# A change to a kernel

A Trainium2 kernel in raw Bass. Each change is traced through the code before it is run; then its result is given, and at the end why.

## The inputs

From the reference program:

~~~python
kernel_name = 'mk_conv_seq_d1_conv_nchw256_22ac59'
~~~

The reference program's inputs, by name, type and shape:

~~~text
x: float32 [8, 256, 56, 56]
L0_conv_xq_w: float32 [512, 128]
L0_conv_xq_b: float32 [512]
L0_conv_xk_w: float32 [512, 128]
L0_conv_xk_b: float32 [512]
L0_conv_xv_w: float32 [512, 128]
L0_conv_xv_b: float32 [512]
L0_conv_xp_w: float32 [128, 512]
L0_conv_xp_b: float32 [128]
L0_conv_rel_x: float32 [4, 3136]
L0_conv_yq_w: float32 [512, 128]
L0_conv_yq_b: float32 [512]
L0_conv_yk_w: float32 [512, 128]
L0_conv_yk_b: float32 [512]
L0_conv_yv_w: float32 [512, 128]
L0_conv_yv_b: float32 [512]
L0_conv_yp_w: float32 [128, 512]
L0_conv_yp_b: float32 [128]
L0_conv_rel_y: float32 [4, 3136]
L0_conv_cp_w: float32 [256, 256]
L0_conv_cp_b: float32 [256]
L0_conv_m1_w: float32 [512, 256]
L0_conv_m1_b: float32 [512]
L0_conv_m2_w: float32 [256, 512]
L0_conv_m2_b: float32 [256]
L0_conv_ls1: float32 [256, 1, 1]
L0_conv_ls2: float32 [256, 1, 1]
~~~

## The kernel

This version passes the check below. Parts that the changes do not touch are left out, as marked.

~~~python
from contextlib import ExitStack
import concourse.bass as bass
from concourse import mybir
F32 = mybir.dt.float32
F32R = mybir.dt.float32r
ALU = mybir.AluOpType
ACT = mybir.ActivationFunctionType
AX_X = mybir.AxisListType.X
P = 128
B, DIM, L = 8, 256, 56
HW = L * L
NH = 4
HALF = DIM // 2
HD = DIM // 2
SCALE = float(HD) ** -0.5
T = DIM // P
FT = 2 * DIM // P
SEQ = 4
BLK = 2 * SEQ * L
STEPS_IMG = L // (2 * SEQ)
STEPS = B * STEPS_IMG
LQ = L // NH
PAD = 64
QW = 2 * SEQ * L
NCOL = 30
C_QB, C_VB, C_PB, C_CPB, C_M1B, C_M2B, C_LS1, C_LS2 = 0, 8, 16, 18, 20, 24, 26, 28
def axial_block_kernel(nc, x, wq, wk, wv, wpT, cpT, m1T, m2T, columns, ls_rows, rel_tiled, out):
    ctx = ExitStack()
    with ctx:
        def sb(name, shape, dt=F32):
            return ctx.enter_context(nc.sbuf_tensor(name, shape, dt))
        def bank(name):
            return ctx.enter_context(nc.psum_tensor(name, [P, 512], F32))
        def sem(name):
            return ctx.enter_context(nc.semaphore(name))
        ident = sb("ident", [P, P])
        cols = sb("cols", [P, NCOL])
# ... lines 38 to 44 left out
        cp_w = sb("cp_w", [P, T, DIM])
        m1_hi = sb("m1_hi", [P, T, 2 * DIM], F32R)
        m1_lo = sb("m1_lo", [P, T, 2 * DIM], F32R)
        m2_w = sb("m2_w", [P, FT, DIM])
        m2_hi = sb("m2_hi", [P, FT, DIM], F32R)
        m2_lo = sb("m2_lo", [P, FT, DIM], F32R)
        cp_bias = sb("cp_bias", [P, T])
        m2_bias = sb("m2_bias", [P, T])
# ... lines 53 to 67 left out
        ax = sb("ax", [P, HW])
        ay = sb("ay", [P, 2 * HW])
        x_tail = sb("x_tail", [P, T, BLK])
        cp_in = sb("cp_in", [P, T, BLK])
        net = sb("net", [P, T, BLK])
        net_hi = sb("net_hi", [P, T, BLK], F32R)
        net_lo = sb("net_lo", [P, T, BLK], F32R)
        hid = sb("hid", [P, FT, BLK])
        hid_hi = sb("hid_hi", [P, FT, BLK], F32R)
        hid_lo = sb("hid_lo", [P, FT, BLK], F32R)
# ... lines 78 to 87 left out
        ps_mlp = [bank("ps_mlp0"), bank("ps_mlp1")]
# ... lines 89 to 93 left out
        ident_made = sem("ident_made")
# ... lines 95 to 99 left out
        tail_loaded = sem("tail_loaded")
        stored = sem("stored")
# ... lines 102 to 122 left out
        o_out = sem("o_out")
        cpin_made = sem("cpin_made")
        cp_done = sem("cp_done")
        net_made = sem("net_made")
        nethi_made = sem("nethi_made")
        netlo_made = sem("netlo_made")
        m1_done = sem("m1_done")
        hid_made = sem("hid_made")
        hidhi_made = sem("hidhi_made")
        hidlo_made = sem("hidlo_made")
        m2_done = sem("m2_done")
        out_made = sem("out_made")
        x_v = x
        out_v = out
        def chunk_of(ap, c, t0, nt):
            src = ap[bass.ds(c // STEPS_IMG, 1), t0 * P:(t0 + nt) * P, bass.ds((c % STEPS_IMG) * BLK, BLK)]
            return src.rearrange("b (t p) n -> p (b t) n", p=P)
        def y_block(buf, s):
            v = buf[:, :].rearrange("p (a h w) -> p a w h", a=2, h=L)
            img, q = s // STEPS_IMG, s % STEPS_IMG
            return v[:, bass.ds(img % 2, 1), bass.ds(q * 2 * SEQ, 2 * SEQ), :].rearrange("p a w h -> p (a w) h")
        block = ctx.enter_context(nc.Block())
        @block.sync
        def _(sp):
            for b in range(T):
                for w, src in enumerate((wq, wk, wv, wpT)):
                    sp.dma_start(stage[:, b, w], src[b].rearrange("(h d) c -> d h c", d=P)).then_inc(weights_in, 16)
            sp.dma_start(st_cp, cpT.rearrange("(t p) o -> p t o", p=P)).then_inc(weights_in, 16)
            sp.dma_start(st_m1, m1T.rearrange("(t p) o -> p t o", p=P)).then_inc(weights_in, 16)
            sp.dma_start(st_m2, m2T.rearrange("(t p) o -> p t o", p=P)).then_inc(weights_in, 16)
            for q in range(STEPS_IMG):
                sp.dma_start(y_image[:, q * BLK:(q + 1) * BLK], chunk_of(x_v, q, 1, 1)[:, 0, :]).then_inc(y_loaded, 16)
            sp.dma_start(x_raw[:, :], chunk_of(x_v, 0, 0, 1)[:, 0, :]).then_inc(x_loaded, 16)
            def load_y(s):
                sp.wait_ge(xpad_made, 2 * s + 2)
                sp.wait_ge(xlo_made, 2 * s + 2)
                n = s + STEPS_IMG
                at = (n // STEPS_IMG) % 2 * HW + n % STEPS_IMG * BLK
                sp.dma_start(y_image[:, bass.ds(at, BLK)], chunk_of(x_v, n, 1, 1)[:, 0, :]).then_inc(y_loaded, 16)
            def load_x(s):
                sp.wait_ge(xpad_made, 2 * s - 1)
                sp.wait_ge(xlo_made, 2 * s - 1)
                sp.dma_start(x_raw[:, :], chunk_of(x_v, s, 0, 1)[:, 0, :]).then_inc(x_loaded, 16)
            def load_tail(c):
                sp.dma_start(x_tail[:, :, :], chunk_of(x_v, c, 0, T)).then_inc(tail_loaded, 16)
            def step(s, y=False, xr=False, tail=False, more=False):
                c = s - STEPS_IMG
                if y:
                    load_y(s)
                if more:
                    sp.wait_ge(net_made, 2 * c + 2)
                    load_tail(c + 1)
                if xr:
                    load_x(s + 2)
                if tail:
                    sp.wait_ge(out_made, 2 * c + 4)
                    sp.dma_start(chunk_of(out_v, c, 0, T), net[:, :, :]).then_inc(stored, 16)
            load_x(1)
            with sp.Fori(0, STEPS_IMG) as s:
                step(s, y=True, xr=True)
            load_tail(0)
            with sp.Fori(STEPS_IMG, STEPS - STEPS_IMG) as s:
                step(s, y=True, xr=True, tail=True, more=True)
            with sp.Fori(STEPS - STEPS_IMG, STEPS - 2) as s:
                step(s, xr=True, tail=True, more=True)
            with sp.Fori(STEPS - 2, STEPS + STEPS_IMG - 1) as s:
                step(s, tail=True, more=True)
            step(STEPS + STEPS_IMG - 1, tail=True)
            sp.wait_ge(stored, 16 * (STEPS + 1))
        @block.tensor
        def _(pe):
# ... lines 194 to 220 left out
            def three(ps, w_hi, w_lo, a_hi, a_lo, first, last):
                mm(ps, w_lo, a_hi, start=first, stop=False)
                mm(ps, w_hi, a_lo, start=False, stop=False)
                return mm(ps, w_hi, a_hi, start=False, stop=last)
# ... lines 225 to 235 left out
            def scores(g, blk, k):
                br, kk = k // 2, k % 2
                pe.wait_ge(u_out, 4 * blk + 4)
                if not isinstance(g, int) or g:
                    pe.wait_ge(added, g)
                for pair in range(2):
                    for hp in range(2):
                        for sq in range(2):
                            n = 4 * kk + 2 * pair + sq
                            at = ((pair * 2 + hp) * 2 + sq) * L
                            last = mm(ps_score[:, at:at + L],
                                      u[:, br, n, 2 * hp:2 * hp + 2, :].rearrange("p h i -> p (h i)"),
                                      x_pad[:, br, n, 0:L], start=True, stop=True)
                last.then_inc(s_done, 1)
# ... lines 250 to 257 left out
            def weigh(g, k, more):
                pe.wait_ge(pt_out, g + 2)
                pe.wait_ge(xt_out, g + 2 if more else g + 1)
                pe.wait_ge(z1_out, g + 1)
                pe.wait_ge(z0_out, g + 1)
                for pair in range(2):
                    for sq in range(2):
                        rows = slice(PAD * sq, PAD * sq + L)
                        last = mm(ps_z[sq][:, pair * NH * L:(pair + 1) * NH * L], x_t[rows, k % 2, pair, :],
                                  prob_t[rows, pair, :], start=True, stop=True)
                last.then_inc(z_done, 1)
            def queries(m, blk, h, bk, free):
                br = h[1]
                pe.wait_ge(xhi_made, blk + 1)
                pe.wait_ge(xlo_made, blk + 1)
                if free is not None:
                    pe.wait_ge(*free)
                three(ps_un[bk][:, 0:BLK], u_hi[:, br, h[0]], u_lo[:, br, h[0]], x_hi[:, br, :], x_lo[:, br, :],
                      True, True).then_inc(u_done, 1)
            def project(blk, br, g, bk, free):
                pe.wait_ge(z0_out, g + 2)
                pe.wait_ge(z1_out, g + 2)
                pe.wait_ge(*free)
                n = BLK // NH
                for h in range(NH):
                    for m in range(NH):
                        last = mm(ps_un[bk][:, h * n:(h + 1) * n], o_w[:, br, h, m],
                                  z[:, h, m].rearrange("p s i -> p (s i)"), start=(m == 0), stop=(m == NH - 1))
                last.then_inc(o_done, 1)
            def mlp(c, k):
                if k == 0:
                    for t in range(T):
                        pe.wait_ge(cpin_made, 2 * c + 2)
                        pe.wait_ge(out_made, 2 * c + 1 + t)
                        for i in range(T):
                            last = mm(ps_mlp[t][:, 0:BLK], cp_w[:, i, t * P:(t + 1) * P], cp_in[:, i, :],
                                      start=(i == 0), stop=(i == T - 1))
                        last.then_inc(cp_done, 1)
                if k == 2:
                    for t in range(FT):
                        pe.wait_ge(nethi_made, c + 1)
                        pe.wait_ge(netlo_made, c + 1)
                        if t < 2:
                            pe.wait_ge(net_made, 2 * c + 1 + t)
                        else:
                            pe.wait_ge(hid_made, 4 * c + t - 1)
                        for i in range(T):
                            last = three(ps_mlp[t % 2][:, 0:BLK], m1_hi[:, i, t * P:(t + 1) * P],
                                         m1_lo[:, i, t * P:(t + 1) * P], net_hi[:, i, :], net_lo[:, i, :],
                                         i == 0, i == T - 1)
                        last.then_inc(m1_done, 1)
                if k == 3:
                    for t in range(T):
                        pe.wait_ge(hidhi_made, c + 2)
                        pe.wait_ge(hidlo_made, 2 * c + 4)
                        pe.wait_ge(hid_made, 4 * c + 4)
                        for i in range(FT):
                            last = three(ps_mlp[t][:, 0:BLK], m2_hi[:, i, t * P:(t + 1) * P],
                                         m2_lo[:, i, t * P:(t + 1) * P], hid_hi[:, i, :], hid_lo[:, i, :],
                                         i == 0, i == FT - 1)
                        last.then_inc(m2_done, 1)
            jobs = [("u", 0), ("u", 1), ("u", 2), ("u", 3), ("o", 0), ("u", 4), ("u", 5), ("u", 6), ("u", 7), ("o", 1)]
            def freed(s, n, emitted):
                for j in range(n - 2, -1, -2):
                    kind, i = jobs[j]
                    if kind == "o":
                        return o_out, 2 * s + i + 3
                    if i in emitted:
                        return u_out, 8 * s + 6 + i + 1
                return (u_out, 8 * s + 6) if n == 0 or n == 1 and isinstance(s, int) and s == 0 else (o_out, 2 * s + 2)
            def step(s, tail, last=False):
                emitted = set()
                n = 0
                for k in range(4):
                    g = 4 * s + k
                    more = not (last and k == 3)
                    if more:
                        values_t(g + 1, (k + 1) % 4)
                    probs_t(g)
                    if more:
                        scores(g + 1, 2 * s + (k + 1) // 2, (k + 1) % 4)
                    weigh(g, k, more)
                    for hh in range(2):
                        if not (last and k > 0):
                            head = 2 * ((k + 3) % 2) + hh
                            blk = 2 * s + (k + 3) // 2
                            queries(None, blk, (head, (k + 3) // 2 % 2), n % 2, freed(s, n, emitted))
                            emitted.add(2 * k + hh)
                        n += 1
                    if tail:
                        mlp(s - STEPS_IMG, k)
                    if k % 2:
                        project(2 * s + k // 2, k // 2, g, n % 2, freed(s, n, emitted))
                        n += 1
# ... lines 352 to 357 left out
            with pe.Fori(STEPS_IMG, STEPS - 1) as s:
                step(s, True)
            step(STEPS - 1, True, last=True)
            with pe.Fori(STEPS, STEPS + STEPS_IMG) as s:
                for k in range(4):
                    mlp(s - STEPS_IMG, k)
        @block.scalar
        def _(act):
            act.dma_start(cols[:, :], columns).then_inc(rel_in, 16)
            for n in range(2):
                act.dma_start(ls_bc[:, n, :], ls_rows[n:n + 1, :].to_broadcast([P, DIM])).then_inc(rel_in, 16)
            act.wait_ge(rel_zeroed, 1)
            for b in range(T):
                for h in range(NH):
                    w = 2 * L - 1
                    src = rel_tiled[b, h, L - 1:L - 1 + L * (w - 1)].rearrange("(i j) -> i j", j=w - 1)[:, 0:L]
                    for sq in range(2):
                        act.dma_start(rel[PAD * (h % 2):PAD * (h % 2) + L, b, h // 2, sq, :], src).then_inc(rel_in, 16)
            for b in range(T):
                act.wait_ge(prep_mm, b + 1)
                nc.scalar.activation(u_hi[:, b].rearrange("p h c -> p (h c)"), ps_un[0][:, :], ACT.Copy,
                                     scale=SCALE).then_inc(prep_act, 1)
# ... lines 380 to 391 left out
            def exps(g):
                act.wait_ge(shifted, g + 1)
                if not isinstance(g, int) or g:
                    act.wait_ge(prob_made, g)
                nc.scalar.activation(expd[:, :], score[:, :], ACT.Exp).then_inc(exped, 1)
            def step(s, tail, last=False):
                n = 0
                c = s - STEPS_IMG
                for k in range(4):
                    g = 4 * s + k
                    act.wait_ge(pt_done, g + 1)
                    act.wait_ge(z_done, g + 1)
                    nc.scalar.activation(prob_t[:, :, :].rearrange("p a (h m i) -> p (a h) m i", m=NH, i=LQ),
                                         ps_pt[:, :].rearrange("p (n i m) -> p n m i", i=PAD // NH, m=NH)[:, :, :, 0:LQ],
                                         ACT.Copy).then_inc(pt_out, 1)
                    if not (last and k == 3):
                        exps(g + 1)
                    act.wait_ge(z_done, g + 2)
                    if k % 2 == 0:
                        act.wait_ge(o_done, 2 * s + k // 2 + 1)
                    take_z(nc.scalar, 1, k).then_inc(z1_out, 1)
                    for hh in range(2):
                        if not (last and k > 0):
                            bank_of[0] = n % 2
                            query_out(8 * s + 2 * k + 6 + hh, 2 * s + (k + 3) // 2, 2 * ((k + 3) % 2) + hh,
                                      (k + 3) // 2 % 2)
                        n += 1
                    n += k % 2
                    if tail:
                        mlp(c, k)
            def take_z(eng, sq, k):
                src = ps_z[sq][:, 0:2 * NH * L].rearrange("p (a n i) -> p a n i", a=2, i=LQ)
                dst = z[:, :, :, :, :].rearrange("p h m (q a s) i -> p q s a (h m) i", q=2, a=2)[:, k % 2, sq]
                return eng.activation(dst, src, ACT.Copy)
            def mlp(c, k):
                if k == 0:
                    act.wait_ge(net_made, 2 * c + 2)
                    act.wait_ge(m1_done, 4 * c + 4)
                    nc.scalar.activation(net_hi[:, :, :].rearrange("p t n -> p (t n)"),
                                         net[:, :, :].rearrange("p t n -> p (t n)"), ACT.Copy).then_inc(nethi_made, 1)
                if k == 2:
                    act.wait_ge(hidhi_made, c + 1)
                    act.wait_ge(hidlo_made, 2 * c + 2)
                    for t in range(FT):
                        act.wait_ge(m1_done, 4 * c + t + 5)
                        nc.scalar.activation(hid[:, t, :], ps_mlp[t % 2][:, 0:BLK], ACT.Gelu,
                                             bias=cols[:, C_M1B + t:C_M1B + t + 1]).then_inc(hid_made, 1)
            act.wait_ge(prep_dve, 19)
            act.wait_ge(pads_zeroed, 3)
            for m in range(6):
                query_out(m, m // 4, m % 4, m // 4)
# ... lines 443 to 445 left out
            with act.Fori(STEPS_IMG, STEPS - 1) as s:
                step(s, True)
            step(STEPS - 1, True, last=True)
            with act.Fori(STEPS, STEPS + STEPS_IMG) as s:
                for k in range(4):
                    mlp(s - STEPS_IMG, k)
        @block.vector
        def _(dve):
            nc.vector.memset(rel[:, :, :, :, :], 0.0).then_inc(rel_zeroed, 1)
# ... lines 455 to 460 left out
            for b in range(T):
# ... lines 462 to 464 left out
                nc.vector.scalar_tensor_tensor(out=u_lo[:, b].rearrange("p h c -> p (h c)"), in0=ps_un[0][:, :],
                                               scalar=SCALE, in1=u_hi[:, b].rearrange("p h c -> p (h c)").bitcast(F32),
                                               op0=ALU.mult, op1=ALU.subtract).then_inc(prep_dve, 1)
                for h in range(NH):
                    nc.vector.tensor_copy(o_w[:, b, h].rearrange("p m o -> p (m o)"), ps_o[h][:, :]).then_inc(prep_dve, 1)
# ... lines 470 to 485 left out
            nc.vector.tensor_tensor(m1_lo[:, :, :].rearrange("p t o -> p (t o)"), st_m1.rearrange("p t o -> p (t o)"),
                                    m1_hi[:, :, :].rearrange("p t o -> p (t o)").bitcast(F32),
                                    ALU.subtract).then_inc(prep_dve, 1)
            dve.wait_ge(prep_dve, 17)
            nc.vector.tensor_tensor(m2_lo[:, :, :].rearrange("p t o -> p (t o)"),
                                    m2_w[:, :, :].rearrange("p t o -> p (t o)"),
                                    m2_hi[:, :, :].rearrange("p t o -> p (t o)").bitcast(F32),
                                    ALU.subtract).then_inc(prep_dve, 1)
            dve.wait_ge(prep_dve, 19)
            dve.wait_ge(pads_zeroed, 3)
            dve.sem_inc(z0_out, 1)
            dve.sem_inc(o_out, 2)
            dve.sem_inc(hidhi_made, 1)
            dve.sem_inc(hidlo_made, 2)
            dve.sem_inc(out_made, 2)
            dve.sem_inc(stored, 16)
            def split_hi(blk, s, br):
                if br == 0:
                    dve.wait_ge(x_loaded, 16 * s + 16)
                    src = x_raw[:, :].rearrange("p (s i) -> p s i", i=L)
                else:
                    dve.wait_ge(y_loaded, 16 * STEPS_IMG * (s // STEPS_IMG + 1))
                    src = y_block(y_image, s)
                if not isinstance(blk, int) or blk >= 2:
                    dve.wait_ge(u_done, 4 * blk - 4)
                nc.vector.tensor_scalar(x_hi[:, br, :].rearrange("p (s i) -> p s i", i=L), src, 1.0, None,
                                        ALU.mult).then_inc(xhi_made, 1)
            def pad(blk, s, br):
                src = x_raw[:, :].rearrange("p (s i) -> p s i", i=L) if br == 0 else y_block(y_image, s)
                if not isinstance(blk, int) or blk >= 2:
                    dve.wait_ge(s_done, 2 * blk)
                    dve.wait_ge(xt_done, 2 * blk - 2)
                nc.vector.tensor_scalar(x_pad[:, br, :, 0:L], src, 1.0, None, ALU.mult).then_inc(xpad_made, 1)
# ... lines 519 to 547 left out
            def step(s, tail, last=False):
                c = s - STEPS_IMG
                for k in range(4):
                    g = 4 * s + k
                    more = not (last and k == 3)
                    if more:
                        values_out(g + 1, (k + 1) % 4)
                        softmax_a(g + 1, (k + 1) % 4)
                    dve.wait_ge(z_done, g + 2)
                    if k % 2 == 0:
                        dve.wait_ge(o_done, 2 * s + k // 2 + 1)
                    src = ps_z[0][:, 0:2 * NH * L].rearrange("p (a n i) -> p a n i", a=2, i=LQ)
                    dst = z[:, :, :, :, :].rearrange("p h m (q a s) i -> p q s a (h m) i", q=2, a=2)[:, k % 2, 0]
                    nc.vector.tensor_copy(dst, src).then_inc(z0_out, 1)
                    if more:
                        softmax_b(g + 1)
                    if not last:
                        if k % 2 == 0:
                            split_hi(2 * s + 2 + k // 2, s + 1, k // 2)
                        else:
                            pad(2 * s + 2 + k // 2, s + 1, k // 2)
                    if tail:
                        mlp(c, k)
                    if k % 2:
                        dve.wait_ge(o_done, 2 * s + k // 2 + 2)
                        if tail:
                            dve.wait_ge(cpin_made, 2 * c + 2)
                        src = ps_un[(4 if k == 1 else 9) % 2][:, 0:BLK].rearrange("p (n s i) -> p n s i", n=NH, i=LQ)
                        if k == 1:
                            dst = ax[:, bass.ds(s % STEPS_IMG * BLK, BLK)].rearrange("p (s n i) -> p n s i", n=NH, i=LQ)
                        else:
                            dst = y_block(ay, s).rearrange("p s (n i) -> p n s i", n=NH)
                        bias = o_bias[:, k // 2, :].unsqueeze(2).unsqueeze(3).to_broadcast([P, NH, 2 * SEQ, LQ])
                        nc.vector.tensor_tensor(dst, src, bias, ALU.add).then_inc(o_out, 1)
            def mlp(c, k):
                if k == 0:
                    for t in range(T):
                        dve.wait_ge(cp_done, 2 * c + t + 3)
                        dve.wait_ge(stored, 16 * c + 16)
                        dve.wait_ge(tail_loaded, 16 * c + 16)
                        nc.vector.scalar_tensor_tensor(out=net[:, t, :], in0=ps_mlp[t][:, 0:BLK],
                                                       scalar=cp_bias[:, t:t + 1], in1=x_tail[:, t, :],
                                                       op0=ALU.add, op1=ALU.add).then_inc(net_made, 1)
                if k == 3:
                    dve.wait_ge(hid_made, 4 * c + 4)
                    dve.wait_ge(m2_done, 2 * c + 2)
                    nc.vector.tensor_copy(hid_hi[:, :, :].rearrange("p t n -> p (t n)"),
                                          hid[:, :, :].rearrange("p t n -> p (t n)")).then_inc(hidhi_made, 1)
                    dve.wait_ge(hidhi_made, c + 2)
                    nc.vector.tensor_tensor(hid_lo[:, 0:2, :].rearrange("p t n -> p (t n)"),
                                            hid[:, 0:2, :].rearrange("p t n -> p (t n)"),
                                            hid_hi[:, 0:2, :].rearrange("p t n -> p (t n)").bitcast(F32),
                                            ALU.subtract).then_inc(hidlo_made, 1)
                    for t in range(T):
                        dve.wait_ge(m2_done, 2 * c + t + 3)
                        nc.vector.scalar_tensor_tensor(out=net[:, t, :], in0=ps_mlp[t][:, 0:BLK],
                                                       scalar=m2_bias[:, t:t + 1], in1=net[:, t, :],
                                                       op0=ALU.add, op1=ALU.add).then_inc(out_made, 1)
            for b in range(T):
                split_hi(b, 0, b)
                pad(b, 0, b)
# ... lines 609 to 613 left out
            with dve.Fori(STEPS_IMG, STEPS - 1) as s:
                step(s, True)
            step(STEPS - 1, True, last=True)
            with dve.Fori(STEPS, STEPS + STEPS_IMG) as s:
                for k in range(4):
                    mlp(s - STEPS_IMG, k)
        @block.gpsimd
        def _(pool):
            nc.gpsimd.memset(ident[:, :], 0.0).then_inc(ident_made, 1)
            pool.wait_ge(ident_made, 1)
            nc.gpsimd.affine_select(out=ident[:, :], in_=ident[:, :], compare_op=ALU.not_equal, fill=1.0, base=0,
                                    pattern=[[-1, P]], channel_multiplier=1).then_inc(ident_made, 1)
            pool.wait_ge(pads_zeroed, 3)
            def split_lo(blk, s, br):
                pool.wait_ge(xhi_made, blk + 1)
                pool.wait_ge(ident_made, 2)
                src = x_raw[:, :].rearrange("p (s i) -> p s i", i=L) if br == 0 else y_block(y_image, s)
                nc.gpsimd.tensor_tensor(x_lo[:, br, :].rearrange("p (s i) -> p s i", i=L), src,
                                        x_hi[:, br, :].rearrange("p (s i) -> p s i", i=L).bitcast(F32),
                                        ALU.subtract).then_inc(xlo_made, 1)
            def normalise(g):
                pool.wait_ge(inverted, g + 1)
                if not isinstance(g, int) or g:
                    pool.wait_ge(pt_done, g)
                nc.gpsimd.tensor_tensor(prob[:, :, 0:L], expd[:, :].rearrange("p (n j) -> p n j", j=L),
                                        row_rec[:, :].unsqueeze(2).to_broadcast([P, 8, L]),
                                        ALU.mult).then_inc(prob_made, 1)
            def mlp(c, k, s):
                if k == 0:
                    pool.wait_ge(tail_loaded, 16 * c + 16)
                    pool.wait_ge(o_out, 2 * s + 2 if s is not None else 2 * STEPS + 2)
                    pool.wait_ge(cp_done, 2 * c + 2)
                    pool.wait_ge(ident_made, 2)
                    at = c % STEPS_IMG * BLK
                    nc.gpsimd.tensor_tensor(cp_in[:, 0, :], ax[:, bass.ds(at, BLK)], x_tail[:, 0, :],
                                            ALU.add).then_inc(cpin_made, 1)
                    nc.gpsimd.tensor_tensor(cp_in[:, 1, :], ay[:, bass.ds(at + c // STEPS_IMG % 2 * HW, BLK)],
                                            x_tail[:, 1, :], ALU.add).then_inc(cpin_made, 1)
                if k == 1:
                    pool.wait_ge(nethi_made, c + 1)
                    pool.wait_ge(m1_done, 4 * c + 4)
                    nc.gpsimd.tensor_tensor(net_lo[:, :, :].rearrange("p t n -> p (t n)"),
                                            net[:, :, :].rearrange("p t n -> p (t n)"),
                                            net_hi[:, :, :].rearrange("p t n -> p (t n)").bitcast(F32),
                                            ALU.subtract).then_inc(netlo_made, 1)
                if k == 3:
                    pool.wait_ge(hidhi_made, c + 2)
                    nc.gpsimd.tensor_tensor(hid_lo[:, 2:4, :].rearrange("p t n -> p (t n)"),
                                            hid[:, 2:4, :].rearrange("p t n -> p (t n)"),
                                            hid_hi[:, 2:4, :].rearrange("p t n -> p (t n)").bitcast(F32),
                                            ALU.subtract).then_inc(hidlo_made, 1)
            def step(s, tail, last=False):
                for k in range(4):
                    if tail:
                        mlp(s - STEPS_IMG, k, s)
                    if not (last and k == 3):
                        normalise(4 * s + k + 1)
                    if not last and k % 2 == 0:
                        split_lo(2 * s + 2 + k // 2, s + 1, k // 2)
            for b in range(T):
                split_lo(b, 0, b)
            normalise(0)
            with pool.Fori(0, STEPS_IMG) as s:
                step(s, False)
            with pool.Fori(STEPS_IMG, STEPS - 1) as s:
                step(s, True)
            step(STEPS - 1, True, last=True)
            with pool.Fori(STEPS, STEPS + STEPS_IMG) as s:
                for k in range(4):
                    mlp(s - STEPS_IMG, k, None)
def kernel(**inputs):
    import numpy as np
    import concourse.bacc as bacc
    from concourse.bass_utils import run_bass_kernel_spmd
    p = {k.removeprefix("L0_conv_"): np.asarray(v) for k, v in inputs.items()}
    def columns(v):
        return v.reshape(-1, P).T
# ... lines 691 to 694 left out
    arrays = {
# ... lines 696 to 705 left out
        "rel_tiled": np.tile(rel_rows, (1, 1, L)),
# ... lines 707 to 709 left out
    args = [nc.dram_tensor(k, v.shape, mybir.dt.from_np(v.dtype), kind="ExternalInput").ap() for k, v in arrays.items()]
    o = nc.dram_tensor("out", (B, DIM, HW), F32, kind="ExternalOutput").ap()
# ... lines 712 to 715 left out
~~~

## The check

Each version is built for the chip and then run in the instruction-level simulator with its race detector on. The run must end, and the outputs must be finite and agree with the reference within bounds. A version can fail by a data race, a semaphore race, a deadlock, NaN or inf, wrong values, a read of memory that it has not written, or a refusal by the build. The simulator fills memory that was never written with NaN and refuses most reads of bytes that still belong to an earlier tile.

## Change 1, to the kernel above

~~~diff
--- before.py
+++ after.py
@@ -19,6 +19,7 @@
 BLK = 2 * SEQ * L
 STEPS_IMG = L // (2 * SEQ)
 STEPS = B * STEPS_IMG
+LAST = STEPS - STEPS_IMG
 LQ = L // NH
 PAD = 64
 QW = 2 * SEQ * L
@@ -69,7 +70,7 @@
         ay = sb("ay", [P, 2 * HW])
         x_tail = sb("x_tail", [P, T, BLK])
         cp_in = sb("cp_in", [P, T, BLK])
-        net = sb("net", [P, T, BLK])
+        nets = [sb("net0", [P, T, BLK]), sb("net1", [P, T, BLK])]
         net_hi = sb("net_hi", [P, T, BLK], F32R)
         net_lo = sb("net_lo", [P, T, BLK], F32R)
         hid = sb("hid", [P, FT, BLK])
@@ -176,7 +177,13 @@
                     load_x(s + 2)
                 if tail:
                     sp.wait_ge(out_made, 2 * c + 4)
-                    sp.dma_start(chunk_of(out_v, c, 0, T), net[:, :, :]).then_inc(stored, 16)
+                    sp.dma_start(chunk_of(out_v, c, 0, T), nets[0][:, :, :]).then_inc(stored, 16)
+            def last_image(c, buf, more=True):
+                if more:
+                    sp.wait_ge(net_made, 2 * c + 4)
+                    load_tail(c + 2)
+                sp.wait_ge(out_made, 2 * c + 4)
+                sp.dma_start(chunk_of(out_v, c, 0, T), nets[buf][:, :, :]).then_inc(stored, 16)
             load_x(1)
             with sp.Fori(0, STEPS_IMG) as s:
                 step(s, y=True, xr=True)
@@ -185,9 +192,16 @@
                 step(s, y=True, xr=True, tail=True, more=True)
             with sp.Fori(STEPS - STEPS_IMG, STEPS - 2) as s:
                 step(s, xr=True, tail=True, more=True)
-            with sp.Fori(STEPS - 2, STEPS + STEPS_IMG - 1) as s:
+            for s in range(STEPS - 2, STEPS):
                 step(s, tail=True, more=True)
-            step(STEPS + STEPS_IMG - 1, tail=True)
+            sp.wait_ge(net_made, 2 * LAST + 2)
+            load_tail(LAST + 1)
+            with sp.Fori(LAST, STEPS - 3, 2) as c:
+                last_image(c, 0)
+                last_image(c + 1, 1)
+            last_image(STEPS - 3, 0)
+            last_image(STEPS - 2, 1, more=False)
+            last_image(STEPS - 1, 0, more=False)
             sp.wait_ge(stored, 16 * (STEPS + 1))
         @block.tensor
         def _(pe):
@@ -284,38 +298,45 @@
                         last = mm(ps_un[bk][:, h * n:(h + 1) * n], o_w[:, br, h, m],
                                   z[:, h, m].rearrange("p s i -> p (s i)"), start=(m == 0), stop=(m == NH - 1))
                 last.then_inc(o_done, 1)
-            def mlp(c, k):
-                if k == 0:
-                    for t in range(T):
-                        pe.wait_ge(cpin_made, 2 * c + 2)
+            def compress(c, first=True):
+                for t in range(T):
+                    pe.wait_ge(cpin_made, 2 * c + 2)
+                    if first:
                         pe.wait_ge(out_made, 2 * c + 1 + t)
-                        for i in range(T):
-                            last = mm(ps_mlp[t][:, 0:BLK], cp_w[:, i, t * P:(t + 1) * P], cp_in[:, i, :],
-                                      start=(i == 0), stop=(i == T - 1))
-                        last.then_inc(cp_done, 1)
-                if k == 2:
-                    for t in range(FT):
-                        pe.wait_ge(nethi_made, c + 1)
-                        pe.wait_ge(netlo_made, c + 1)
-                        if t < 2:
-                            pe.wait_ge(net_made, 2 * c + 1 + t)
-                        else:
-                            pe.wait_ge(hid_made, 4 * c + t - 1)
-                        for i in range(T):
-                            last = three(ps_mlp[t % 2][:, 0:BLK], m1_hi[:, i, t * P:(t + 1) * P],
-                                         m1_lo[:, i, t * P:(t + 1) * P], net_hi[:, i, :], net_lo[:, i, :],
-                                         i == 0, i == T - 1)
-                        last.then_inc(m1_done, 1)
-                if k == 3:
-                    for t in range(T):
-                        pe.wait_ge(hidhi_made, c + 2)
-                        pe.wait_ge(hidlo_made, 2 * c + 4)
-                        pe.wait_ge(hid_made, 4 * c + 4)
-                        for i in range(FT):
-                            last = three(ps_mlp[t][:, 0:BLK], m2_hi[:, i, t * P:(t + 1) * P],
-                                         m2_lo[:, i, t * P:(t + 1) * P], hid_hi[:, i, :], hid_lo[:, i, :],
-                                         i == 0, i == FT - 1)
-                        last.then_inc(m2_done, 1)
+                    else:
+                        pe.wait_ge(hid_made, 4 * c - 1 + t)
+                    for i in range(T):
+                        last = mm(ps_mlp[t][:, 0:BLK], cp_w[:, i, t * P:(t + 1) * P], cp_in[:, i, :],
+                                  start=(i == 0), stop=(i == T - 1))
+                    last.then_inc(cp_done, 1)
+            def expand(c, t, first=True):
+                pe.wait_ge(nethi_made, c + 1)
+                pe.wait_ge(netlo_made, c + 1)
+                if t >= 2:
+                    pe.wait_ge(hid_made, 4 * c + t - 1)
+                elif first:
+                    pe.wait_ge(net_made, 2 * c + 1 + t)
+                else:
+                    pe.wait_ge(out_made, 2 * c + 1 + t)
+                for i in range(T):
+                    last = three(ps_mlp[t % 2][:, 0:BLK], m1_hi[:, i, t * P:(t + 1) * P],
+                                 m1_lo[:, i, t * P:(t + 1) * P], net_hi[:, i, :], net_lo[:, i, :],
+                                 i == 0, i == T - 1)
+                last.then_inc(m1_done, 1)
+            def contract(c, first=True):
+                for t in range(T):
+                    if first:
+                        pe.wait_ge(hid_made, 4 * c + 3 + t)
+                    else:
+                        pe.wait_ge(net_made, 2 * c + 3 + t)
+                    for i in range(FT):
+                        if t == 0 and i % 2 == 0:
+                            pe.wait_ge(hidhi_made, 2 * c + 3 + i // 2)
+                            pe.wait_ge(hidlo_made, 2 * c + 3 + i // 2)
+                        last = three(ps_mlp[t][:, 0:BLK], m2_hi[:, i, t * P:(t + 1) * P],
+                                     m2_lo[:, i, t * P:(t + 1) * P], hid_hi[:, i, :], hid_lo[:, i, :],
+                                     i == 0, i == FT - 1)
+                    last.then_inc(m2_done, 1)
             jobs = [("u", 0), ("u", 1), ("u", 2), ("u", 3), ("o", 0), ("u", 4), ("u", 5), ("u", 6), ("u", 7), ("o", 1)]
             def freed(s, n, emitted):
                 for j in range(n - 2, -1, -2):
@@ -337,6 +358,10 @@
                     if more:
                         scores(g + 1, 2 * s + (k + 1) // 2, (k + 1) % 4)
                     weigh(g, k, more)
+                    c = s - STEPS_IMG
+                    if tail and k == 1:
+                        expand(c, 0)
+                        expand(c, 1)
                     for hh in range(2):
                         if not (last and k > 0):
                             head = 2 * ((k + 3) % 2) + hh
@@ -344,8 +369,13 @@
                             queries(None, blk, (head, (k + 3) // 2 % 2), n % 2, freed(s, n, emitted))
                             emitted.add(2 * k + hh)
                         n += 1
-                    if tail:
-                        mlp(s - STEPS_IMG, k)
+                    if tail and k == 0:
+                        compress(c)
+                    if tail and k == 1:
+                        expand(c, 2)
+                        expand(c, 3)
+                    if tail and k == 3:
+                        contract(c)
                     if k % 2:
                         project(2 * s + k // 2, k // 2, g, n % 2, freed(s, n, emitted))
                         n += 1
@@ -358,9 +388,17 @@
             with pe.Fori(STEPS_IMG, STEPS - 1) as s:
                 step(s, True)
             step(STEPS - 1, True, last=True)
-            with pe.Fori(STEPS, STEPS + STEPS_IMG) as s:
-                for k in range(4):
-                    mlp(s - STEPS_IMG, k)
+            def last_image(c, more=True):
+                for t in range(FT):
+                    expand(c, t, first=isinstance(c, int) and c == LAST)
+                if more:
+                    compress(c + 1, first=False)
+                contract(c, first=not more)
+            compress(LAST)
+            last_image(LAST)
+            with pe.Fori(LAST + 1, STEPS - 1) as c:
+                last_image(c)
+            last_image(STEPS - 1, more=False)
         @block.scalar
         def _(act):
             act.dma_start(cols[:, :], columns).then_inc(rel_in, 16)
@@ -410,6 +448,9 @@
                     if k % 2 == 0:
                         act.wait_ge(o_done, 2 * s + k // 2 + 1)
                     take_z(nc.scalar, 1, k).then_inc(z1_out, 1)
+                    if tail and k == 1:
+                        hidden(c, 0)
+                        hidden(c, 1)
                     for hh in range(2):
                         if not (last and k > 0):
                             bank_of[0] = n % 2
@@ -417,25 +458,27 @@
                                       (k + 3) // 2 % 2)
                         n += 1
                     n += k % 2
-                    if tail:
-                        mlp(c, k)
+                    if tail and k == 0:
+                        split_net(c, 0)
+                    if tail and k == 1:
+                        hidden(c, 2)
+                        hidden(c, 3)
             def take_z(eng, sq, k):
                 src = ps_z[sq][:, 0:2 * NH * L].rearrange("p (a n i) -> p a n i", a=2, i=LQ)
                 dst = z[:, :, :, :, :].rearrange("p h m (q a s) i -> p q s a (h m) i", q=2, a=2)[:, k % 2, sq]
                 return eng.activation(dst, src, ACT.Copy)
-            def mlp(c, k):
-                if k == 0:
-                    act.wait_ge(net_made, 2 * c + 2)
-                    act.wait_ge(m1_done, 4 * c + 4)
-                    nc.scalar.activation(net_hi[:, :, :].rearrange("p t n -> p (t n)"),
-                                         net[:, :, :].rearrange("p t n -> p (t n)"), ACT.Copy).then_inc(nethi_made, 1)
-                if k == 2:
-                    act.wait_ge(hidhi_made, c + 1)
+            def split_net(c, buf):
+                act.wait_ge(net_made, 2 * c + 2)
+                act.wait_ge(m1_done, 4 * c + 4)
+                nc.scalar.activation(net_hi[:, :, :].rearrange("p t n -> p (t n)"),
+                                     nets[buf][:, :, :].rearrange("p t n -> p (t n)"), ACT.Copy).then_inc(nethi_made, 1)
+            def hidden(c, t):
+                if t == 0:
+                    act.wait_ge(hidhi_made, 2 * c + 2)
                     act.wait_ge(hidlo_made, 2 * c + 2)
-                    for t in range(FT):
-                        act.wait_ge(m1_done, 4 * c + t + 5)
-                        nc.scalar.activation(hid[:, t, :], ps_mlp[t % 2][:, 0:BLK], ACT.Gelu,
-                                             bias=cols[:, C_M1B + t:C_M1B + t + 1]).then_inc(hid_made, 1)
+                act.wait_ge(m1_done, 4 * c + t + 5)
+                nc.scalar.activation(hid[:, t, :], ps_mlp[t % 2][:, 0:BLK], ACT.Gelu,
+                                     bias=cols[:, C_M1B + t:C_M1B + t + 1]).then_inc(hid_made, 1)
             act.wait_ge(prep_dve, 19)
             act.wait_ge(pads_zeroed, 3)
             for m in range(6):
@@ -446,9 +489,16 @@
             with act.Fori(STEPS_IMG, STEPS - 1) as s:
                 step(s, True)
             step(STEPS - 1, True, last=True)
-            with act.Fori(STEPS, STEPS + STEPS_IMG) as s:
-                for k in range(4):
-                    mlp(s - STEPS_IMG, k)
+            def last_image(c, buf, more=True):
+                for t in range(FT):
+                    hidden(c, t)
+                if more:
+                    split_net(c + 1, 1 - buf)
+            split_net(LAST, 0)
+            with act.Fori(LAST, STEPS - 1, 2) as c:
+                last_image(c, 0)
+                last_image(c + 1, 1)
+            last_image(STEPS - 1, 0, more=False)
         @block.vector
         def _(dve):
             nc.vector.memset(rel[:, :, :, :, :], 0.0).then_inc(rel_zeroed, 1)
@@ -495,7 +545,7 @@
             dve.wait_ge(pads_zeroed, 3)
             dve.sem_inc(z0_out, 1)
             dve.sem_inc(o_out, 2)
-            dve.sem_inc(hidhi_made, 1)
+            dve.sem_inc(hidhi_made, 2)
             dve.sem_inc(hidlo_made, 2)
             dve.sem_inc(out_made, 2)
             dve.sem_inc(stored, 16)
@@ -566,8 +616,12 @@
                             split_hi(2 * s + 2 + k // 2, s + 1, k // 2)
                         else:
                             pad(2 * s + 2 + k // 2, s + 1, k // 2)
-                    if tail:
-                        mlp(c, k)
+                    if tail and k == 0:
+                        add_net(c, 0, 16 * c + 16)
+                    if tail and k == 1:
+                        split_hidden(c)
+                    if tail and k == 3:
+                        add_out(c, 0)
                     if k % 2:
                         dve.wait_ge(o_done, 2 * s + k // 2 + 2)
                         if tail:
@@ -579,30 +633,31 @@
                             dst = y_block(ay, s).rearrange("p s (n i) -> p n s i", n=NH)
                         bias = o_bias[:, k // 2, :].unsqueeze(2).unsqueeze(3).to_broadcast([P, NH, 2 * SEQ, LQ])
                         nc.vector.tensor_tensor(dst, src, bias, ALU.add).then_inc(o_out, 1)
-            def mlp(c, k):
-                if k == 0:
-                    for t in range(T):
-                        dve.wait_ge(cp_done, 2 * c + t + 3)
-                        dve.wait_ge(stored, 16 * c + 16)
-                        dve.wait_ge(tail_loaded, 16 * c + 16)
-                        nc.vector.scalar_tensor_tensor(out=net[:, t, :], in0=ps_mlp[t][:, 0:BLK],
-                                                       scalar=cp_bias[:, t:t + 1], in1=x_tail[:, t, :],
-                                                       op0=ALU.add, op1=ALU.add).then_inc(net_made, 1)
-                if k == 3:
-                    dve.wait_ge(hid_made, 4 * c + 4)
-                    dve.wait_ge(m2_done, 2 * c + 2)
-                    nc.vector.tensor_copy(hid_hi[:, :, :].rearrange("p t n -> p (t n)"),
-                                          hid[:, :, :].rearrange("p t n -> p (t n)")).then_inc(hidhi_made, 1)
-                    dve.wait_ge(hidhi_made, c + 2)
-                    nc.vector.tensor_tensor(hid_lo[:, 0:2, :].rearrange("p t n -> p (t n)"),
-                                            hid[:, 0:2, :].rearrange("p t n -> p (t n)"),
-                                            hid_hi[:, 0:2, :].rearrange("p t n -> p (t n)").bitcast(F32),
-                                            ALU.subtract).then_inc(hidlo_made, 1)
-                    for t in range(T):
-                        dve.wait_ge(m2_done, 2 * c + t + 3)
-                        nc.vector.scalar_tensor_tensor(out=net[:, t, :], in0=ps_mlp[t][:, 0:BLK],
-                                                       scalar=m2_bias[:, t:t + 1], in1=net[:, t, :],
-                                                       op0=ALU.add, op1=ALU.add).then_inc(out_made, 1)
+            def add_net(c, buf, free):
+                for t in range(T):
+                    dve.wait_ge(cp_done, 2 * c + t + 3)
+                    dve.wait_ge(stored, free)
+                    dve.wait_ge(tail_loaded, 16 * c + 16)
+                    nc.vector.scalar_tensor_tensor(out=nets[buf][:, t, :], in0=ps_mlp[t][:, 0:BLK],
+                                                   scalar=cp_bias[:, t:t + 1], in1=x_tail[:, t, :],
+                                                   op0=ALU.add, op1=ALU.add).then_inc(net_made, 1)
+            def split_hidden(c):
+                dve.wait_ge(m2_done, 2 * c + 2)
+                for t in (0, 2):
+                    dve.wait_ge(hid_made, 4 * c + t + 2)
+                    nc.vector.tensor_copy(hid_hi[:, t:t + 2, :].rearrange("p t n -> p (t n)"),
+                                          hid[:, t:t + 2, :].rearrange("p t n -> p (t n)")).then_inc(hidhi_made, 1)
+                dve.wait_ge(hidhi_made, 2 * c + 3)
+                nc.vector.tensor_tensor(hid_lo[:, 0:2, :].rearrange("p t n -> p (t n)"),
+                                        hid[:, 0:2, :].rearrange("p t n -> p (t n)"),
+                                        hid_hi[:, 0:2, :].rearrange("p t n -> p (t n)").bitcast(F32),
+                                        ALU.subtract).then_inc(hidlo_made, 1)
+            def add_out(c, buf):
+                for t in range(T):
+                    dve.wait_ge(m2_done, 2 * c + t + 3)
+                    nc.vector.scalar_tensor_tensor(out=nets[buf][:, t, :], in0=ps_mlp[t][:, 0:BLK],
+                                                   scalar=m2_bias[:, t:t + 1], in1=nets[buf][:, t, :],
+                                                   op0=ALU.add, op1=ALU.add).then_inc(out_made, 1)
             for b in range(T):
                 split_hi(b, 0, b)
                 pad(b, 0, b)
@@ -614,9 +669,16 @@
             with dve.Fori(STEPS_IMG, STEPS - 1) as s:
                 step(s, True)
             step(STEPS - 1, True, last=True)
-            with dve.Fori(STEPS, STEPS + STEPS_IMG) as s:
-                for k in range(4):
-                    mlp(s - STEPS_IMG, k)
+            def last_image(c, buf, more=True):
+                split_hidden(c)
+                if more:
+                    add_net(c + 1, 1 - buf, 16 * c + 16)
+                add_out(c, buf)
+            add_net(LAST, 0, 16 * LAST + 16)
+            with dve.Fori(LAST, STEPS - 1, 2) as c:
+                last_image(c, 0)
+                last_image(c + 1, 1)
+            last_image(STEPS - 1, 0, more=False)
         @block.gpsimd
         def _(pool):
             nc.gpsimd.memset(ident[:, :], 0.0).then_inc(ident_made, 1)
@@ -638,34 +700,38 @@
                 nc.gpsimd.tensor_tensor(prob[:, :, 0:L], expd[:, :].rearrange("p (n j) -> p n j", j=L),
                                         row_rec[:, :].unsqueeze(2).to_broadcast([P, 8, L]),
                                         ALU.mult).then_inc(prob_made, 1)
-            def mlp(c, k, s):
-                if k == 0:
-                    pool.wait_ge(tail_loaded, 16 * c + 16)
-                    pool.wait_ge(o_out, 2 * s + 2 if s is not None else 2 * STEPS + 2)
-                    pool.wait_ge(cp_done, 2 * c + 2)
-                    pool.wait_ge(ident_made, 2)
-                    at = c % STEPS_IMG * BLK
-                    nc.gpsimd.tensor_tensor(cp_in[:, 0, :], ax[:, bass.ds(at, BLK)], x_tail[:, 0, :],
-                                            ALU.add).then_inc(cpin_made, 1)
-                    nc.gpsimd.tensor_tensor(cp_in[:, 1, :], ay[:, bass.ds(at + c // STEPS_IMG % 2 * HW, BLK)],
-                                            x_tail[:, 1, :], ALU.add).then_inc(cpin_made, 1)
-                if k == 1:
-                    pool.wait_ge(nethi_made, c + 1)
-                    pool.wait_ge(m1_done, 4 * c + 4)
-                    nc.gpsimd.tensor_tensor(net_lo[:, :, :].rearrange("p t n -> p (t n)"),
-                                            net[:, :, :].rearrange("p t n -> p (t n)"),
-                                            net_hi[:, :, :].rearrange("p t n -> p (t n)").bitcast(F32),
-                                            ALU.subtract).then_inc(netlo_made, 1)
-                if k == 3:
-                    pool.wait_ge(hidhi_made, c + 2)
-                    nc.gpsimd.tensor_tensor(hid_lo[:, 2:4, :].rearrange("p t n -> p (t n)"),
-                                            hid[:, 2:4, :].rearrange("p t n -> p (t n)"),
-                                            hid_hi[:, 2:4, :].rearrange("p t n -> p (t n)").bitcast(F32),
-                                            ALU.subtract).then_inc(hidlo_made, 1)
+            def add_input(c):
+                pool.wait_ge(o_out, 2 * (STEPS_IMG * (c // STEPS_IMG) + STEPS_IMG) + 2)
+                pool.wait_ge(tail_loaded, 16 * c + 16)
+                pool.wait_ge(cp_done, 2 * c + 2)
+                pool.wait_ge(ident_made, 2)
+                at = c % STEPS_IMG * BLK
+                nc.gpsimd.tensor_tensor(cp_in[:, 0, :], ax[:, bass.ds(at, BLK)], x_tail[:, 0, :],
+                                        ALU.add).then_inc(cpin_made, 1)
+                nc.gpsimd.tensor_tensor(cp_in[:, 1, :], ay[:, bass.ds(at + c // STEPS_IMG % 2 * HW, BLK)],
+                                        x_tail[:, 1, :], ALU.add).then_inc(cpin_made, 1)
+            def split_net(c, buf):
+                pool.wait_ge(nethi_made, c + 1)
+                pool.wait_ge(m1_done, 4 * c + 4)
+                nc.gpsimd.tensor_tensor(net_lo[:, :, :].rearrange("p t n -> p (t n)"),
+                                        nets[buf][:, :, :].rearrange("p t n -> p (t n)"),
+                                        net_hi[:, :, :].rearrange("p t n -> p (t n)").bitcast(F32),
+                                        ALU.subtract).then_inc(netlo_made, 1)
+            def split_hidden(c):
+                pool.wait_ge(hidhi_made, 2 * c + 4)
+                nc.gpsimd.tensor_tensor(hid_lo[:, 2:4, :].rearrange("p t n -> p (t n)"),
+                                        hid[:, 2:4, :].rearrange("p t n -> p (t n)"),
+                                        hid_hi[:, 2:4, :].rearrange("p t n -> p (t n)").bitcast(F32),
+                                        ALU.subtract).then_inc(hidlo_made, 1)
             def step(s, tail, last=False):
+                c = s - STEPS_IMG
                 for k in range(4):
-                    if tail:
-                        mlp(s - STEPS_IMG, k, s)
+                    if tail and k == 0:
+                        add_input(c)
+                    if tail and k == 1:
+                        split_net(c, 0)
+                    if tail and k == 2:
+                        split_hidden(c)
                     if not (last and k == 3):
                         normalise(4 * s + k + 1)
                     if not last and k % 2 == 0:
@@ -678,9 +744,18 @@
             with pool.Fori(STEPS_IMG, STEPS - 1) as s:
                 step(s, True)
             step(STEPS - 1, True, last=True)
-            with pool.Fori(STEPS, STEPS + STEPS_IMG) as s:
-                for k in range(4):
-                    mlp(s - STEPS_IMG, k, None)
+            def last_image(c, buf, more=True):
+                if more:
+                    add_input(c + 1)
+                split_hidden(c)
+                if more:
+                    split_net(c + 1, 1 - buf)
+            add_input(LAST)
+            split_net(LAST, 0)
+            with pool.Fori(LAST, STEPS - 1, 2) as c:
+                last_image(c, 0)
+                last_image(c + 1, 1)
+            last_image(STEPS - 1, 0, more=False)
 def kernel(**inputs):
     import numpy as np
     import concourse.bacc as bacc
~~~

### Trace

1. The diff, in its order.
   - Constants: `LAST = STEPS - STEPS_IMG` = 56 - 7 = 49.
   - SBUF: `net` becomes `nets[0]` and `nets[1]`, adding 2*448*4 = 3584 bytes per partition.
   - SP: the store reads `nets[0]`. New `last_image(c, buf)` touches `x_tail`, `net_made`, `out_made`, `stored`.
   - PE: `mlp` becomes `compress`, `expand`, `contract`, with new waits on `hidhi_made` and `hidlo_made`. `expand` moves to k=1. The tail loop is software-pipelined.
   - ACT: `split_net` at k=0, `hidden` at k=1. The tail alternates buffers.
   - DVE: `hidhi_made` starts at 2. `add_net` at k=0, `split_hidden` at k=1 with two copies into `hid_hi`, `add_out` at k=3.
   - Pool: `add_input` with a new `o_out` count, `split_net` at k=1, `split_hidden` at k=2. The tail is pipelined.

2. Space and names. Growth is 3.5 KiB and the total cannot be formed because allocations are left out. Every printed use of `net` is replaced by `nets[...]`. No operand moves to a forbidden memory: Pool still touches only SBUF.

3. SP counts. The main steps through s=55 have c=48: `net_made` 98, then `load_tail(49)`. Next, `sp.wait_ge(net_made, 2 * LAST + 2)` = 100 precedes `load_tail(50)`, so x_tail(49) has been read by `add_net(49)`, which itself depends on `cp_in(49)`. `Fori(49, 53, 2)` gives images 49 to 52, followed by 53, 54 and 55. The loads are c+2 = 51, 52, 53, 54, 55. Nothing is skipped. Buffers are 0,1,0,1,0,1,0 on SP. On ACT, DVE and Pool, `Fori(49, 55, 2)` covers 49 to 54 and then 55 on buffer 0, which agrees.

4. Can `add_net(c + 1, 1 - buf, 16 * c + 16)` overwrite an unstored buffer? `stored` starts at 16, so 16c+16 covers stores through c-1, the last user of buffer `1 - buf`. DVE passes that wait before `add_out(c)`, hence before store c is issued, so the count cannot be filled by store c's partial increments. Stores 54 and 55 may both be in flight, but the final wait is 16*57, the full total.

5. `o_out` on Pool: `2 * (STEPS_IMG * (c // STEPS_IMG) + STEPS_IMG) + 2`. For c=0 it is 16: the start value 2 plus 14 for image 0. For c=24 it is 2*28+2 = 58, and for c=49 it is 114, all blocks. In a main step s=c+7 at most 2s+2 is requested, so no future value is needed. The `ax` slot is rewritten only after `dve.wait_ge(cpin_made, 2 * c + 2)`. `ay` uses the other image parity.

6. PSUM banks `ps_mlp` in the tail, taking c=50.
   - `expand(50,0)` waits `out_made` 101, which is `add_out(49)` t=0 (2 + 2*49 + 1), so that bank has been read.
   - `expand(50,2)` waits `hid_made` 201, the Gelu of t=0.
   - `compress(51)` waits `hid_made` 203 and 204, the Gelus of t=2 and t=3.
   - `contract(50)` waits `net_made` 103 and 104, the reads of `compress(51)`.
   - For c=49, `expand` waits `net_made` 99 and 100. For c=55, `contract` uses `hid_made` 223 and 224. Each bank is read before its next writer.

7. Possible cycle in the main loop. PE at k=1 runs `expand(c,0/1)`, queries, `expand(c,2/3)`, project. ACT at k=1 runs `exps`, `take_z`, `hidden` 0/1, `query_out`, `hidden` 2/3. DVE finishes `softmax_b` and `pad` before `split_hidden`, then waits for the project. Pool's `split_net` at k=1 needs ACT's k=0 `nethi_made`, and `split_hidden` at k=2 needs `hidhi_made` from DVE's k=1. All printed arrows point backwards; bodies such as `softmax_a` and `query_out` are left out.
   Tail: Pool `add_input(c+1)` → PE `compress(c+1)` → DVE `add_net(c+1)` → PE `contract(c)` → DVE `add_out(c)`. That chain has no cycle either.

8. Reuse of `hid`, `hid_hi`, `net_hi`. `hidden(c,0)` waits `hidhi_made` 2c+2 and `hidlo_made` 2c+2, full totals for c-1. `split_hidden(c)` waits `m2_done` 2c+2, `contract(c-1)` finished. `split_net(c+1)` waits `m1_done` 4c+8, all four expands of c. DVE's low subtraction follows `dve.wait_ge(hidhi_made, 2 * c + 3)`, and only DVE increments `hidhi_made`. These reuses are covered.

9. `hidlo_made` has two producers. DVE writes `hid_lo[:, 0:2, :]` and Pool writes `hid_lo[:, 2:4, :]`, each with `.then_inc(hidlo_made, 1)`. The removed PE wait was 2c+4, the full total. The new one is `pe.wait_ge(hidlo_made, 2 * c + 3 + i // 2)`, so for i=0 it is 2c+3, which one increment of either producer reaches. Is DVE's increment necessarily first? Pool waits `hidhi_made` 2c+4, DVE's second copy, which is issued before DVE's subtraction. Nothing orders Pool's subtraction after DVE's.

10. Does another wait protect i=0 in a main step? `weigh` at k=3 waits `z0_out` g+1 = 4s+4. The start value 1 plus 4s+3 completions includes k=2's copy, which DVE runs after k=1's `split_hidden`. The Trainium skill calls the VectorE queue strict FIFO, so on a FIFO reading DVE's half is finished there, though the wait itself still accepts either increment.

11. A middle tail trip, c=50: `contract(50, first=False)` first waits `net_made` 103, produced by `add_net(51)`, which DVE issues after `split_hidden(50)`. This again covers DVE's half indirectly.

12. The last trip, c=55: `last_image(STEPS - 1, more=False)` calls `contract(55, first=True)`. Its waits are `hid_made` 223, `hidhi_made` 113, `hidlo_made` 113. `hidlo_made` is 112 before this image. There is no `add_net(56)` and no `weigh`. DVE's second copy lifts `hidhi_made` to 114; then DVE subtracts halves 0:2 while Pool subtracts 2:4, concurrently. If Pool's increment makes 113 first, PE passes and `three` reads `hid_lo[:, 0, :]` through `mm(ps, w_hi, a_lo, ...)` while DVE still writes it. `hid_made` 223 comes from ACT before the subtraction, and `hidhi_made` 113 comes from the first copy, so neither closes this gap. The i=2 wait of 114 comes too late for i=0 and i=1.

13. Weighing. Space, double buffering, banks and the pipelined counts close. What remains is the partial count on a semaphore incremented by two unordered engines, with nothing else covering it at image 55. Pool's subtraction is likely slower, so the values may well come out right on one schedule, but a race detector judges the ordering. The underlying memory overlap could be reported as a data race; the cause, however, is a wait that either of two increments can meet. The forecast is a semaphore race on `hidlo_made`.

Verdict before the run: it fails with a semaphore race (chance of passing: 10 in 100).

### Result

The version failed with a semaphore race.

~~~text
SemaphoreRace: PE (I-1554) waits for semaphore $142 hidlo_made >= 113, which can be met by DVE (I-2668) (incremented it to 113) and also by Pool (I-3007) (incremented it to 114): on hardware the wait may pass after either.
~~~

## Trying a fix

Step 12 found it: at c=55 the PE wait `hidlo_made >= 113` may pass on Pool's increment instead of DVE's. A repair must put DVE's increment first. A Pool wait for `2 * c + 3` does so on the existing semaphore and keeps the split waits of `contract`.

~~~diff
--- before.py
+++ after.py
@@ -720,4 +720,5 @@
             def split_hidden(c):
                 pool.wait_ge(hidhi_made, 2 * c + 4)
+                pool.wait_ge(hidlo_made, 2 * c + 3)
                 nc.gpsimd.tensor_tensor(hid_lo[:, 2:4, :].rearrange("p t n -> p (t n)"),
                                         hid[:, 2:4, :].rearrange("p t n -> p (t n)"),
~~~

Both increments of image c-1 precede `contract(c - 1)`, which DVE awaits through `m2_done`, so `2 * c + 3` can only be DVE's increment. Pool's follows it, which makes PE's first wait unambiguous and leaves `2 * c + 4` as the full total. DVE's subtraction needs nothing from Pool's `split_hidden`, so no cycle arises. No space or count changes. The remaining risk is a later fault, such as a store or value error at the end of the tail. Chance of passing: 91 in 100.

The patched version passed the check.

The run confirms that one added Pool wait removes the race for the simulator; the patched version was not run on a chip. It cures the fault but adds more order than needed: Pool reads nothing that DVE's subtraction writes, yet now starts after it, in every image. The freedom of the two subtractions to come in either order is given up, while the split waits of `contract` stay. Putting DVE's increment first was not the only repair, as the try has it. One semaphore for each producer, with PE waiting for DVE's before i=0 and for Pool's before i=2 and ACT waiting for both, would need no order between the two. The try's use of `m2_done` takes its start value to be 2, which is set in lines left out.

## Why change 1 failed

The rule that decides comes from the message: a wait that either of two unordered increments can meet may pass after either. An increment that the wait does not count is safe when it is ordered after the wait, or after the increments that the wait counted. The passing kernel had these two producers too, but PE waited `2 * c + 4`, the full total.

A chip could be harmed (not run). If Pool finishes first, PE reads `hid_lo[:, 0, :]` while DVE writes it, or with image 54's low parts. The Trainium skill, on SBUF, says that a DVE instruction with two SBUF inputs and a Pool instruction reading SBUF exclude each other on a shared port. Pool starting first would therefore hold DVE back, and PE could pass before DVE has written its half.

The trace in hindsight. Steps 9 and 12 decided it: the partial count, and the last image, where no other wait covers DVE's half. Both hold on that, but step 12 has the two subtractions run concurrently, which the shared port does not allow on a chip; the race needs only that their order is open. Steps 10 and 11 explain why earlier images are covered indirectly: `z0_out` in the main loop, `net_made` from `add_net(c + 1)` in the tail. Step 7 rested partly on left-out bodies such as `softmax_a` and `query_out`. The patched version keeps the double buffering, the `o_out` counts and the bank order, so those doubts are settled for the simulator only.

To carry over. When a wait for the full total of a semaphore with two producing engines is split into partial counts, check whether each partial count can be met by the other engine's increment, and test the last trip apart, where waits on the next item's work fall away.
